# A change to a kernel

A Trainium2 kernel in raw Bass. Each change is traced through the code before it is run; then its result is given, and at the end why.

## The inputs

From the reference program:

~~~python
kernel_name = 'mk_adaln_ffn_d1_seqx_r2_54912a'
_drawn_inputs = setup_inputs
def setup_inputs(seed: int=0):
    np.random.seed(seed)
    _w = jnp.asarray
    def _rec_inputs():
        import jax
        import jax.numpy as jnp
        _rk = jax.random.key(seed)
        x = -7.109e-05 + 0.9999 * jax.random.normal(jax.random.fold_in(_rk, 1), (8, 512, 512), jnp.float32)
        _lenS = 512 - jax.random.randint(jax.random.fold_in(_rk, 7), (8,), 0, max(1, 512 // 4) + 1, jnp.int32)
        _lenS2 = 512 - jax.random.randint(jax.random.fold_in(_rk, 8), (8,), 0, max(1, 512 // 4) + 1, jnp.int32)
        cond_512 = 0.0061147 + 1.02565 * jax.random.normal(jax.random.fold_in(_rk, 11), (8, 256), jnp.float32)
        return (x, cond_512)
    x, cond_512 = _rec_inputs()
    def _L0_cond_setup():
        import jax, jax.numpy as jnp
        import numpy as np
        W_DIM = 256
        CLAMP = 256.0
        key = jax.random.key(seed)
        ks = jax.random.split(key, 6)
        B, L, C = (8, 4096, 512)
        return {'x': jax.random.normal(ks[0], (B, L, C), dtype=jnp.float32), 'w': jax.random.normal(ks[1], (B, W_DIM), dtype=jnp.float32), 'weight': jax.random.normal(ks[2], (C, C), dtype=jnp.float32), 'bias': jax.random.normal(ks[3], (C,), dtype=jnp.float32), 'affine_w': jax.random.normal(ks[4], (C, W_DIM), dtype=jnp.float32), 'affine_b': jnp.ones((C,), dtype=jnp.float32)}
    _L0_cond_all = _L0_cond_setup()
    _L0_cond_in = {k: v for k, v in _L0_cond_all.items() if k in ('weight', 'bias', 'affine_w', 'affine_b')}
    del _L0_cond_all
    def _L0_ffn_setup():
        import jax, jax.numpy as jnp
        import numpy as np
        from math import ceil
        CAPACITY_FACTOR = 2.0
        MIN_CAPACITY = 4
        key = jax.random.key(seed)
        ks = jax.random.split(key, 4)
        B, S, D, Di, E = (4, 1024, 512, 2048, 8)
        x = jax.random.normal(ks[0], (B, S, D), dtype=jnp.float32)
        Wr = jax.random.normal(ks[1], (D, E), dtype=jnp.float32) * D ** (-0.5)
        W1 = jax.random.normal(ks[2], (E, D, Di), dtype=jnp.float32) * D ** (-0.5)
        b1 = jnp.zeros((E, Di), dtype=jnp.float32)
        W2 = jax.random.normal(ks[3], (E, Di, D), dtype=jnp.float32) * Di ** (-0.5)
        b2 = jnp.zeros((E, D), dtype=jnp.float32)
        return {'x': x, 'Wr': Wr, 'W1': W1, 'b1': b1, 'W2': W2, 'b2': b2}
    _L0_ffn_all = _L0_ffn_setup()
    _L0_ffn_in = {k: v for k, v in _L0_ffn_all.items() if k in ('Wr', 'W1', 'b1', 'W2', 'b2')}
    del _L0_ffn_all
    return {'x': x, 'cond_512': cond_512, 'L0_cond_weight': _L0_cond_in['weight'], 'L0_cond_bias': _L0_cond_in['bias'], 'L0_cond_affine_w': _L0_cond_in['affine_w'], 'L0_cond_affine_b': _L0_cond_in['affine_b'], 'L0_ffn_Wr': _L0_ffn_in['Wr'], 'L0_ffn_W1': _L0_ffn_in['W1'], 'L0_ffn_b1': _L0_ffn_in['b1'], 'L0_ffn_W2': _L0_ffn_in['W2'], 'L0_ffn_b2': _L0_ffn_in['b2']}
def setup_inputs(seed=0):
    import zlib
    import numpy as np
    out = dict(_drawn_inputs(seed))
    spreads = {'L0_cond_affine_b': (1.0, 0.2), 'L0_ffn_b1': (0.0, 0.272), 'L0_ffn_b2': (0.0, 0.1)}
    factors = {}
    for name, (base, spread) in spreads.items():
        noise = np.random.default_rng([zlib.crc32(name.encode()), seed]).standard_normal(out[name].shape)
        drawn = base * np.exp(spread * noise) if base else spread * noise
        out[name] = jnp.asarray(drawn.astype(out[name].dtype))
    for name, factor in factors.items():
        out[name] = (out[name] * factor).astype(out[name].dtype)
    return out
~~~

## The kernel

This version passes the check below. Parts that the changes do not touch are left out, as marked.

~~~python
import concourse.bass as bass
from concourse import mybir
from contextlib import ExitStack
def adaln_moe_kernel(nc, xT, x, condT, WT, biasT, affWT, affbT, WrT, W1, b1T, W2, b2, out):
    f32 = mybir.dt.float32
    f32r = mybir.dt.float32r
    bf16 = mybir.dt.bfloat16
    i32 = mybir.dt.int32
    u32 = mybir.dt.uint32
    u16 = mybir.dt.uint16
    ALU = mybir.AluOpType
    ACT = mybir.ActivationFunctionType
    AX = mybir.AxisListType
    NB = 8
    NT = 32
    E = 8
# ... lines 17 to 24 left out
    with ctx:
        def sb(name, shape, dt):
            return ctx.enter_context(nc.sbuf_tensor(name, shape, dt))
        def sem(name):
            return ctx.enter_context(nc.semaphore(name))
# ... lines 30 to 49 left out
        OH0 = at("OH0", 16, [128, 4, 8, 128], bf16)
# ... lines 51 to 59 left out
        YH = at("YH", 32, [128, 4, 512], f32r)
        YL = at("YL", 40, [128, 4, 512], f32r)
# ... lines 62 to 68 left out
        RH = sb("RH", [128, 5, NT, 8], bf16)
        HM = sb("HM", [128, NT, 8], bf16)
        S = sb("S", [128, NT, E], f32)
# ... lines 72 to 76 left out
        io128 = sb("io128", [128, 128], f32)
# ... lines 78 to 90 left out
        RW = sb("RW", [128, 4, 2 * E], f32r)
# ... lines 92 to 100 left out
        mx = sb("mx", [128, 4], f32)
        lg = sb("lg", [128, 4, E], f32)
        ex = sb("ex", [128, 4, E], f32)
        sm = sb("sm", [128, 4], f32)
        rs = sb("rs", [128, 4], f32)
# ... lines 106 to 108 left out
        sa = YL[:, 2, 0:256]
        sbq = YL[:, 3, 0:256]
        sr = WSQ[:, 2, 0:2 * NT].rearrange("p (e t) -> p e t", e=2)
        sr2 = WSQ[:, 2, 256:256 + 2 * NT].rearrange("p (e t) -> p e t", e=2)
        XW = XF[:, :, :].rearrange("p a n -> p (a n)")
        taken = [0]
        def early(dims, dt):
# ... lines 116 to 118 left out
            words = (n + 1) // 2 if dt == bf16 else n
            v = XW[:, taken[0]:taken[0] + words]
            taken[0] += words
# ... lines 122 to 126 left out
        sty2 = early([4, NB], f32)
        dv = early([4, NB], f32)
        dsq = early([4, NB], f32)
        dr = early([4, NB], f32)
        de = early([4, NB], f32)
        Jm = early([128], i32)
        slo0 = early([NT], i32)
        shi0 = early([NT], i32)
# ... lines 135 to 138 left out
        S0 = sb("S0", [128, NT], f32)[:, :]
        ge0 = early([7, NT], bf16)
        cnt0 = early([7], bf16)
        mge = early([2, NT], bf16)
        sc0 = early([2 * NT], f32)
        sw0 = early([2, NT], f32)
        sl0 = early([NT], i32)
# ... lines 146 to 150 left out
        iot = sb("iot", [128, 128, 8], bf16)
        io8 = sb("io8", [128, 8, NT], bf16)
        HM0 = HM[:, :, :].rearrange("p t h -> p (t h)").rearrange("p (h t) -> p h t", h=8)
        RH0 = RH[:, :, :, :].rearrange("p v t h -> p (v t h)").rearrange("p (v h t) -> p v h t", v=5, h=8)
        OHT = OH0[:, :, :, :].rearrange("p q k n -> p q (k n)").rearrange("p q (n k) -> p q n k", k=8)
        V = sb("V", [128, 5, 2, NT], bf16)
        slb = sb("slb", [128, NT], bf16)
        shb = sb("shb", [128, NT], bf16)
# ... lines 159 to 161 left out
        Pt = ctx.enter_context(nc.psum_tensor("Pt", [128, 4, 512], f32))
        BB = [BBt[:, i, :] for i in range(4)]
        TB, IB = Pt[:, 0, :], Pt[:, 1, :]
        AB = [Pt[:, 2, :], Pt[:, 3, :]]
# ... lines 166 to 171 left out
        def planes(b, h, c):
            return YP[b % 2][:, :, 4 * h + c, :]
        def words(b, c):
            return YT[b % 2][:, c, :].bitcast(u16).rearrange("p (t n h) -> p t n h", t=4, h=2)
# ... lines 176 to 233 left out
        s_yh = sem("s_yh")
        s_yl = sem("s_yl")
        s_wr = sem("s_wr")
        s_idr = sem("s_idr")
        s_lg = sem("s_lg")
        s_ex = sem("s_ex")
        s_S = sem("s_S")
        s_pu = sem("s_pu")
        s_pl = sem("s_pl")
        s_rt = [sem(f"s_rt{i}") for i in range(4)]
        s_rp = sem("s_rp")
        s_l1 = sem("s_l1")
        s_lt = sem("s_lt")
# ... lines 247 to 249 left out
        s_hm = sem("s_hm")
# ... lines 251 to 266 left out
        s_R = sem("s_R")
        s_oh = sem("s_oh")
# ... lines 269 to 323 left out
        def _(eng):
# ... lines 325 to 356 left out
            def load_b2(e):
                eng.dma_start(B2[:, e % 2, :], b2[e:e + 1, :].broadcast_to([128, 512])).then_inc(s_b2[e % 2], 16)
# ... lines 359 to 363 left out
            def y_rows(b):
                eng.wait_ge(s_pu, 4 * (b + 1))
                eng.wait_ge(s_pl, 4 * (b + 1))
# ... lines 367 to 376 left out
            for b in range(2, NB):
# ... lines 378 to 383 left out
            for b in (NB - 3, NB - 2):
                y_rows(b)
                y_store(b)
            y_rows(NB - 1)
            y_store(NB - 1)
# ... lines 389 to 429 left out
        def _(eng):
# ... lines 431 to 435 left out
            eng.iota(io128[:, :], pattern=[[1, 128]], base=0, channel_multiplier=0,
                     allow_small_or_imprecise_dtypes=True).then_inc(s_cst, 1)
            eng.iota(Jt[:, :], pattern=[[1, 128]], base=128, channel_multiplier=-1).then_inc(s_cst, 1)
            eng.iota(V[:, 0, :, :], pattern=[[0, 2 * NT]], base=0, channel_multiplier=1,
                     allow_small_or_imprecise_dtypes=True).then_inc(s_cst, 1)
            eng.iota(V[:, 1, :, :], pattern=[[0, 2], [128, NT]], base=0, channel_multiplier=0,
# ... lines 442 to 444 left out
            eng.affine_select(out=PS[:, :], in_=PS[:, :], compare_op=ALU.not_equal, fill=1.0,
                              base=0, pattern=[[-1, E]], channel_multiplier=1).then_inc(s_p, 1)
            eng.wait_ge(s_p, 3)
            eng.affine_select(out=PS[:, :], in_=PS[:, :], compare_op=ALU.not_equal, fill=1.0,
                              base=-E, pattern=[[-1, E]], channel_multiplier=1).then_inc(s_cst, 1)
# ... lines 450 to 456 left out
            eng.iota(iot[:, :, :], pattern=[[1, 128], [0, 8]], base=0, channel_multiplier=0,
                     allow_small_or_imprecise_dtypes=True).then_inc(s_cst, 1)
            eng.iota(io8[:, :, :], pattern=[[1, 8], [0, NT]], base=0, channel_multiplier=0,
# ... lines 460 to 466 left out
            Sf = S[:, :, 0:2].rearrange("p t e -> p e t")
            eng.iota(VS[:, :, :, 0], pattern=[[128, NT], [0, E]], base=0, channel_multiplier=1)
            eng.wait_ge(s_S, NB)
            for t in range(4):
                eng.wait_ge(s_rt[t], 16 * (NB - 1))
            eng.tensor_copy(V[:, 2, :, :], Sf).then_inc(s_p, 1)
            eng.wait_ge(s_p, 6)
            eng.tensor_tensor(sr, Sf, V[:, 2, :, :], ALU.subtract).then_inc(s_p, 1)
            eng.wait_ge(s_p, 7)
            eng.tensor_copy(V[:, 3, :, :], sr).then_inc(s_p, 1)
            eng.wait_ge(s_p, 8)
            eng.tensor_tensor(sr2, sr, V[:, 3, :, :], ALU.subtract).then_inc(s_p, 1)
            eng.wait_ge(s_p, 9)
            eng.tensor_copy(V[:, 4, :, :], sr2).then_inc(s_V, 1)
# ... lines 481 to 486 left out
            def slot_rows(e):
                for t in range(NT):
# ... lines 489 to 491 left out
                eng.wait_ge(s_tab, 16 * NT * (e - 1))
# ... lines 493 to 504 left out
            def scatter(k, e, c, src):
                eng.wait_ge(s_ob, k + 1)
                eng.indirect_dma_start(
                    out[:, :], bass.IndirectOffsetOnAxis(token(e, c), 0),
                    src, None,
                    compute_op=ALU.add).then_inc(s_sc, 16)
# ... lines 511 to 515 left out
            eng.tensor_copy(VS[:, :, :, 1].bitcast(f32), S[:, :, :]).then_inc(s_vs, 1)
# ... lines 517 to 538 left out
        def _(eng):
            def xm_hi(b, cs):
# ... lines 541 to 543 left out
                for c in cs:
                    eng.activation(XC[:, b % 2, 0, c, :], XB[b % 2][:, c, :], ACT.Copy,
                                   scale=sty[:, c, b:b + 1]).then_inc(s_xmh, 1)
            def evac(b, o):
                eng.wait_ge(s_cp, 4 * b + o + 1)
                if b >= 2:
                    eng.wait_ge(s_yl, 4 * (b - 1))
                eng.activation(YT[b % 2][:, o, :], BB[o][:, :], ACT.Identity,
                               scale=dco[:, o, b:b + 1], bias=biasc[:, o:o + 1]).then_inc(s_ce, 1)
            def y_hi(b, c):
# ... lines 554 to 556 left out
                eng.activation(YH[:, c, :], YT[b % 2][:, c, :], ACT.Copy).then_inc(s_yh, 1)
            def upper(b, c):
# ... lines 559 to 562 left out
                eng.activation(planes(b, 0, c), words(b, c)[:, :, :, 1], ACT.Copy).then_inc(s_pu, 1)
            def l1(b):
                eng.wait_ge(s_rp, b + 1)
                if b:
                    eng.wait_ge(s_lt, b)
                eng.activation(L1[:, :], (TB, IB)[b % 2][0:2 * E, :], ACT.Copy).then_inc(s_l1, 1)
            def exps(b):
                eng.wait_ge(s_lg, b + 1)
                eng.activation(ex[:, :, :], lg[:, :, :], ACT.Exp).then_inc(s_ex, 1)
            for c in range(4):
                eng.wait_ge(s_wt[c], 16)
                eng.activation(wt(0, c), WTraw[:, c, :], ACT.Copy).then_inc(s_wth, 1)
                eng.wait_ge(s_sty, c + 1)
                eng.wait_ge(s_x0[c], 16)
                eng.activation(XC[:, 0, 0, c, :], XB[0][:, c, :], ACT.Copy,
# ... lines 578 to 581 left out
            eng.activation(RW[:, :, 0:E], wr[:, :, :], ACT.Copy).then_inc(s_wr, 1)
            eng.wait_ge(s_id, 1)
            eng.activation(IR[:, :], ident[:, :], ACT.Copy).then_inc(s_idr, 1)
# ... lines 585 to 588 left out
            for b in range(NB):
# ... lines 590 to 594 left out
                if b:
                    l1(b - 1)
                if 0 < b < NB - 1:
                    xm_hi(b + 1, (0, 1))
                evac(b, 2)
                if b == 0:
                    evac(b, 3)
                for c in range(3):
                    y_hi(b, c)
                if 0 < b < NB - 1:
                    xm_hi(b + 1, (2, 3))
                if b:
                    exps(b - 1)
                    evac(b, 3)
# ... lines 609 to 618 stand in the diff
                    eng.wait_ge(s_A, i - 2)
                eng.activation(W1S[:, i % 3, 0, :], W1R[:, i % 3, :], ACT.Copy).then_inc(s_w1h, 1)
            def w2_hi(i):
                eng.wait_ge(s_raw2[i % 3], 16 * (i // 3 + 1))
                if i >= 3:
                    eng.wait_ge(s_B, i - 2)
                elif i < 3:
                    eng.wait_ge(s_cp, 4 * NB)
                eng.activation(W2S[:, i % 3, 0, :], W2R[:, i % 3, :], ACT.Copy).then_inc(s_w2h, 1)
            def x_upper(r):
                eng.wait_ge(s_xt[r % 4], 16 * (r // 4 + 1))
# ... lines 630 to 636 left out
                eng.activation(halves(r)[:, :, 1], XU[:, r % 4, 0:4, :].rearrange("p c n -> p (c n)"),
                               ACT.Copy).then_inc(s_it, 1)
            def x_hi(n):
# ... lines 640 to 642 left out
                eng.activation(XT0[n // 4][:, 0, :, 128 * t:128 * t + 128],
                               XF[:, n % 2, :].rearrange("p (c n) -> p c n", c=4), ACT.Copy).then_inc(s_xh, 1)
            def xp_hi(M):
# ... lines 646 to 655 left out
                eng.activation(XT[:, 0:3, 0, :, q], XFB[:, 1:4, :].rearrange("p b (k n) -> p b k n", k=2),
                               ACT.Copy).then_inc(s_xhr, 1)
                eng.wait_ge(s_T, M + 1)
                eng.activation(XT[:, 3:7, 0, :, q], TT4[:, :, :].rearrange("p b (k n) -> p b k n", k=2),
                               ACT.Copy).then_inc(s_xht, 1)
            def hi_raw(g):
                n, u = g // 8, g + 8 * (g // 8)
                eng.wait_ge(s_raw[u % 3], 32 * (u // 3 + 1))
                if g == 0:
                    eng.wait_ge(s_cp, 4 * NB)
# ... lines 666 to 673 left out
                eng.activation(wslot(g)[:, 0, 0:3, :], RAW[:, u % 3, 1:4, :], ACT.Copy).then_inc(s_whr, 1)
            def hi_S(g):
# ... lines 676 to 678 left out
                eng.activation(wslot(g)[:, 0, 3:7, :], ST[:, :, :], ACT.Copy).then_inc(s_whs, 1)
            def copy_p1(g):
# ... lines 681 to 683 left out
                eng.activation(P1C, (Pt, BBt)[g % 2][:, PA, :], ACT.Copy).then_inc(s_cp1, 1)
            def hidden_bias(j):
                return b1[:, NJ + j:NJ + j + 1]
            def gelu_db(g):
# ... lines 688 to 691 left out
                eng.activation(H[:, j % 16, :].rearrange("p (a n) -> p a n", a=2), (Pt, BBt)[g % 2][:, PB:PD + 1, :],
                               ACT.Gelu, bias=hidden_bias(j)).then_inc(s_gdb, 1)
            def gelu_ca(g):
# ... lines 695 to 697 left out
                eng.activation(H[:, j % 16, :].rearrange("p (a n) -> p a n", a=2), (Pt, BBt)[g % 2][:, PC:PA + 1:3, :],
                               ACT.Gelu, bias=hidden_bias(j)).then_inc(s_gca, 1)
            def chunk_hi(jj):
# ... lines 701 to 709 left out
                eng.activation(wk(jj)[:, 0, :], RAW[:, u % 3, :, :].rearrange("p b n -> p (b n)")
                               [:, 512 * (j % 2):512 * (j % 2) + 512], ACT.Copy).then_inc(s_v2h, 1)
                eng.wait_ge(s_gdb, 8 * n + j // 2 + 1)
                eng.wait_ge(s_gca, 8 * n + j // 2 + 1)
                eng.activation(hslot(j)[:, 0, :], H[:, j, :], ACT.Copy).then_inc(s_hh, 1)
            def tail_hi(j):
                eng.wait_ge(s_hlo, 16 * (NX - 1) + j + 1)
                eng.activation(hk(j)[:, 0, :], H[:, j, 384:512], ACT.Copy).then_inc(s_th, 1)
            def gated_bias(n, t):
# ... lines 719 to 725 left out
                eng.activation(bg(n, t), B2[:, e % 2, :], ACT.Copy, scale=gate(e, t)).then_inc(s_bg, 1)
# ... lines 727 to 759 left out
            for t in range(4):
                eng.activation(BG0[:, t, :], B2[:, 0, :], ACT.Copy, scale=G[:, 0, 4 + t:5 + t]).then_inc(s_bg, 1)
# ... lines 762 to 797 left out
        def _(eng):
            chain = [0]
            def link(ins):
                chain[0] += 1
                ins.then_inc(s_v, 1)
                eng.wait_ge(s_v, chain[0])
            eng.wait_ge(s_c["aff"], 48)
            def style(c):
                eng.wait_ge(s_sp, c + 1)
                eng.scalar_tensor_tensor(sty[:, c, :], (TB, IB, *AB)[c][:, 0:8], 1.0 / 16.0,
                                         affb[:, c:c + 1].broadcast_to([128, NB]), ALU.mult, ALU.add).then_inc(s_sty, 1)
            def xm_lo_chunk(b, c):
                eng.wait_ge(s_xmh, 4 * b + c + 1)
                eng.scalar_tensor_tensor(XC[:, b % 2, 1, c, :], XB[b % 2][:, c, :], sty[:, c, b:b + 1],
                                         asf(XC[:, b % 2, 0, c, :]), ALU.mult, ALU.subtract).then_inc(s_xml, 1)
            for c in range(4):
# ... lines 814 to 817 left out
                eng.tensor_tensor(wt(1, c), WTraw[:, c, :], asf(wt(0, c)), ALU.subtract).then_inc(s_wtl, 1)
# ... lines 819 to 824 left out
                if c == 0:
                    eng.tensor_tensor(sty2[:, :, :], sty[:, :, :], sty[:, :, :], ALU.mult).then_inc(s_sty, 1)
# ... lines 827 to 832 left out
            link(eng.tensor_scalar(Jm[:, :], Jt[:, :], 7, None, ALU.bitwise_and))
            link(eng.tensor_scalar(BO[:, :], Jm[:, :], 0.0, None, ALU.is_equal))
            link(eng.scalar_tensor_tensor(TRI[:, :], Jt[:, :], 128.0, BO[:, :], ALU.is_gt, ALU.mult))
            link(eng.tensor_scalar(BOS[:, :], BO[:, :], 2.0 ** 64, None, ALU.mult))
            eng.tensor_scalar(DT[:, :], Jt[:, :], 128.0, -1.0, ALU.is_lt, ALU.mult)
# ... lines 838 to 841 left out
            link(last)
            eng.wait_ge(s_wr, 1)
            eng.tensor_tensor(RW[:, :, E:2 * E], wr[:, :, :], asf(RW[:, :, 0:E]),
                              ALU.subtract).then_inc(s_wr, 1)
            eng.wait_ge(s_dp, 16)
            eng.tensor_scalar(dv[:, :, :], TB[:, 0:32].rearrange("p (c b) -> p c b", c=4), 1e-8, None,
                              ALU.add).then_inc(s_dvv, 1)
            eng.wait_ge(s_dsq, 1)
            link(eng.reciprocal(dr[:, :, :], dsq[:, :, :]))
            link(eng.tensor_tensor(de[:, :, :], dv[:, :, :], dr[:, :, :], ALU.mult))
            link(eng.tensor_tensor(de[:, :, :], de[:, :, :], dr[:, :, :], ALU.mult))
            link(eng.tensor_scalar(de[:, :, :], de[:, :, :], -0.5, 1.5, ALU.mult, ALU.add))
            eng.tensor_tensor(dco[:, :, :], dr[:, :, :], de[:, :, :], ALU.mult).then_inc(s_dco, 1)
# ... lines 855 to 858 left out
            def y_lo(b, c):
                eng.wait_ge(s_yh, 4 * b + c + 1)
                eng.tensor_tensor(YL[:, c, :], YT[b % 2][:, c, :], asf(YH[:, c, :]),
                                  ALU.subtract).then_inc(s_yl, 1)
            def lower(b, c):
                if b >= 2 and c == 0:
                    for t in range(4):
                        eng.wait_ge(s_rt[t], 16 * (b - 1))
                eng.wait_ge(s_cl, 4 * b + c + 1)
                eng.tensor_copy(planes(b, 1, c), words(b, c)[:, :, :, 0]).then_inc(s_pl, 1)
            def softmax(q):
                eng.wait_ge(s_lt, q + 1)
                lt = AB[q % 2][:, 0:4 * E].rearrange("p (t e) -> p t e", t=4)
                link(eng.tensor_reduce(mx[:, :], lt, AX.X, ALU.max))
                if q:
                    eng.wait_ge(s_ex, q)
                eng.tensor_tensor(lg[:, :, :], lt, mx[:, :, None].broadcast_to([128, 4, E]),
                                  ALU.subtract).then_inc(s_lg, 1)
                eng.wait_ge(s_ex, q + 1)
                link(eng.tensor_reduce(sm[:, :], ex[:, :, :], AX.X, ALU.add))
                link(eng.reciprocal(rs[:, :], sm[:, :]))
                eng.tensor_tensor(S[:, 4 * q:4 * q + 4, :], ex[:, :, :],
                                  rs[:, :, None].broadcast_to([128, 4, E]), ALU.mult).then_inc(s_S, 1)
            for b in range(NB):
                clip(b, 0)
                if b:
                    lower(b - 1, 2)
                    lower(b - 1, 3)
                clip(b, 1)
                if 0 < b < NB - 1:
                    xm_lo(b + 1, (0, 1))
                clip(b, 2)
                if b == 0:
                    clip(b, 3)
                for c in range(3):
                    y_lo(b, c)
                if 0 < b < NB - 1:
                    xm_lo(b + 1, (2, 3))
                if b:
# ... lines 898 to 911 stand in the diff
                                       C0f[:, 1:8, None].broadcast_to([128, 7, NT]), ALU.is_ge))
                with nc.allow_low_precision(reason="counts up to 32 are exact"):
                    eng.tensor_reduce(cnt0[:, :], ge0[:, :, :], AX.X, ALU.add).then_inc(s_cnt0, 1)
                eng.tensor_tensor(CN[:, :, :], C0[:, :, None].broadcast_to([128, 8, 8]),
                                  TT[:, m + 1:m + 2, :].broadcast_to([128, 8, 8]), ALU.bitwise_or).then_inc(s_v, 1)
                chain[0] += 1
                eng.wait_ge(s_pc0, m + 1)
                eng.wait_ge(s_v, chain[0])
                link(eng.tensor_tensor(CNf[:, 1:8, :], (IB, AB[0])[m % 2][:, 0:7, None].broadcast_to([128, 7, 8]),
                                       CNf[:, 1:8, :], ALU.min))
                link(eng.tensor_reduce(C0f, CNf.rearrange("p i j -> p j i"), AX.X, ALU.max))
            eng.tensor_scalar(mge[:, 0, :], S0, C0f[:, 0:1], None, ALU.is_gt)
            eng.tensor_scalar(mge[:, 1, :], S0, C0f[:, 0:1], None, ALU.is_equal).then_inc(s_m0, 1)
            eng.wait_ge(s_rk0, 1)
            tot, rk = AB[1][:, 0:2 * NT], AB[1][:, 2 * NT:4 * NT]
            link(eng.tensor_tensor_scan(sc0[:, :], tot, sw0.rearrange("p k t -> p (k t)"), 0.0, ALU.add, ALU.add))
            link(eng.tensor_tensor(sw0[:, :, :].rearrange("p k t -> p (k t)"), sc0[:, :], rk, ALU.add))
            link(eng.tensor_tensor(sw0[:, :, :], sw0[:, :, :], mge[:, :, :], ALU.mult))
            link(eng.scalar_tensor_tensor(sl0[:, :], sw0[:, 0, :], -1.0, sw0[:, 1, :], ALU.add, ALU.add))
            eng.tensor_scalar(slo0[:, :], sl0[:, :], 127, None, ALU.bitwise_and)
            link(eng.tensor_scalar(shi0[:, :], sl0[:, :], 7, None, ALU.arith_shift_right))
            eng.tensor_copy(shb[:, :], shi0[:, :])
            link(eng.tensor_copy(slb[:, :], slo0[:, :]))
            candf, cnextf = cand[:, :].bitcast(f32), cnext[:, :, :].bitcast(f32)
            def prepare():
# ... lines 937 to 939 left out
                link(eng.tensor_copy(S2[:, :], TB[:, 0:256]))
                link(eng.tensor_copy(S2h.bitcast(u16), S2[:, :].bitcast(u16)[:, 1::2]))
            def count(n):
                step = 1 << (28 - 2 * n)
                fine = step < 1 << 16
                for k in range(1, 4):
                    dst = (junk, sg, se)[k - 1]
                    last = eng.tensor_scalar(dst if fine else dst[:, 0:128].bitcast(bf16), S2[:, :] if fine else S2h, candf[:, k:k + 1], None, ALU.is_ge, ALU.add,
# ... lines 948 to 953 left out
            def select(n):
                eng.wait_ge(s_pc, n + 1)
                eng.wait_ge(s_v, chain[0])
                link(eng.tensor_tensor(cnextf[:, 1:4, :], (IB, TB)[n % 2][:, 0:3, None].broadcast_to([128, 3, 4]),
                                       cnextf[:, 1:4, :], ALU.min))
                link(eng.tensor_reduce(candf, cnextf.rearrange("p i j -> p j i"), AX.X, ALU.max))
            thr = candf[:, 0:1]
            def ranks():
                for h in range(2):
                    q = slice(128 * h, 128 * h + 128)
                    eng.tensor_scalar(mg[:, q], S2[:, q], thr, None, ALU.is_gt, ALU.add, accum_out=r1[:, h:h + 1])
                    last = eng.tensor_scalar(me[:, q], S2[:, q], thr, None, ALU.is_equal, ALU.add,
# ... lines 966 to 968 left out
                for h in range(2):
                    q = slice(128 * h, 128 * h + 128)
                    eng.tensor_tensor_scan(sg[:, q], mg[:, q], mg[:, q], 0.0, ALU.add, ALU.max)
                    last = eng.tensor_tensor_scan(se[:, q], me[:, q], me[:, q], 0.0, ALU.add, ALU.max)
                link(last)
            def offsets():
                eng.wait_ge(s_off, 1)
                for h in range(2):
                    q = slice(128 * h, 128 * h + 128)
                    eng.scalar_tensor_tensor(sa[:, q], sg[:, q], IB[:, h:h + 1], mg[:, q], ALU.add, ALU.mult)
                    eng.scalar_tensor_tensor(sbq[:, q], se[:, q], IB[:, 2 + h:3 + h], me[:, q],
                                             ALU.add, ALU.mult).then_inc(s_slot, 1)
            def slots():
                eng.wait_ge(s_slt, 1)
                bits = TB[:, 0:256].bitcast(i32)
                link(eng.tensor_scalar(slot[:, :, :].rearrange("p t e -> p (t e)").bitcast(i32), bits, 0x7FFFFF, None,
# ... lines 985 to 987 left out
                link(eng.tensor_scalar(shi0[:, :], mine, 7, None, ALU.arith_shift_right))
                eng.tensor_copy(shb[:, :], shi0[:, :])
                eng.tensor_copy(slb[:, :], slo0[:, :]).then_inc(s_sl, 1)
            def search(i):
                if 2 <= i <= 14:
                    select(i - 1)
                    count(i)
                if i == 15:
                    select(14)
                    ranks()
                if i == 16:
                    offsets()
                if i == 17:
                    slots()
            def build_rhs(e):
# ... lines 1003 to 1017 stand in the diff
                with nc.allow_low_precision(reason="token numbers below 4096 are exact"):
                    eng.tensor_reduce(idx[:, e, :], v[:, :, 0:2], AX.X, ALU.add).then_inc(s_idx, 1)
# ... lines 1020 to 1026 stand in the diff
                eng.tensor_tensor(W1S[:, i % 3, 1, :], W1R[:, i % 3, :], asf(W1S[:, i % 3, 0, :]),
                                  ALU.subtract).then_inc(s_w1l, 1)
            def w2_lo(i):
                eng.wait_ge(s_w2h, i + 1)
                eng.tensor_tensor(W2S[:, i % 3, 1, :], W2R[:, i % 3, :], asf(W2S[:, i % 3, 0, :]),
                                  ALU.subtract).then_inc(s_w2l, 1)
            def x_lower(r):
                eng.wait_ge(s_xt[r % 4], 16 * (r // 4 + 1))
                if r < 10:
                    if r >= 2:
                        eng.wait_ge(s_xh, r - 1)
# ... lines 1038 to 1044 left out
            def x_lo(n):
                eng.wait_ge(s_xh, n + 1)
                q = slice(128 * (n % 4), 128 * (n % 4) + 128)
                eng.tensor_tensor(XT0[n // 4][:, 1, :, q], XF[:, n % 2, :].rearrange("p (c n) -> p c n", c=4),
                                  asf(XT0[n // 4][:, 0, :, q]), ALU.subtract).then_inc(s_xl, 1)
            def xp_sums(M):
# ... lines 1051 to 1055 left out
                link(eng.tensor_tensor(TT4[:, 0:2, :], XFB[:, 0:1, :].broadcast_to([128, 2, 256]), XFB[:, 1:3, :],
                                       ALU.subtract))
                link(eng.tensor_tensor(TT4[:, 2, :], XFB[:, 1, :], TT4[:, 1, :], ALU.subtract))
                eng.tensor_tensor(TT4[:, 3, :], XFB[:, 3, :], TT4[:, 2, :], ALU.subtract).then_inc(s_T, 1)
            def xp_lo(M):
                q = slice(128 * (M % 4), 128 * (M % 4) + 128)
                eng.wait_ge(s_xhr, M + 1)
                eng.tensor_tensor(XT[:, 0:3, 1, :, q], XFB[:, 1:4, :].rearrange("p b (k n) -> p b k n", k=2),
                                  asf(XT[:, 0:3, 0, :, q]), ALU.subtract).then_inc(s_xlr, 1)
                eng.wait_ge(s_xht, M + 1)
                eng.wait_ge(s_T, M + 1)
                eng.tensor_tensor(XT[:, 3:7, 1, :, q], TT4[:, :, :].rearrange("p b (k n) -> p b k n", k=2),
                                  asf(XT[:, 3:7, 0, :, q]), ALU.subtract).then_inc(s_xlt, 1)
            def sums(g):
# ... lines 1070 to 1078 left out
                eng.tensor_tensor(ST[:, 0, :], r[:, 0, :], r[:, 1, :], ALU.add).then_inc(s_v, 1)
                eng.tensor_tensor(ST[:, 2, :], r[:, 0, :], r[:, 2, :], ALU.subtract)
                eng.wait_ge(s_v, first)
                link(eng.tensor_tensor(ST[:, 1, :], ST[:, 0, :], r[:, 2, :], ALU.subtract))
                eng.tensor_tensor(ST[:, 3, :], r[:, 3, :], ST[:, 1, :], ALU.subtract).then_inc(s_sS, 1)
            def lo_raw(g):
                u = g + 8 * (g // 8)
                eng.wait_ge(s_whr, g + 1)
                eng.tensor_tensor(wslot(g)[:, 1, 0:3, :], RAW[:, u % 3, 1:4, :], asf(wslot(g)[:, 0, 0:3, :]),
                                  ALU.subtract).then_inc(s_wlr, 1)
            def lo_S(g):
                eng.wait_ge(s_whs, g + 1)
                eng.wait_ge(s_sS, g + 1)
                eng.tensor_tensor(wslot(g)[:, 1, 3:7, :], ST[:, :, :], asf(wslot(g)[:, 0, 3:7, :]),
                                  ALU.subtract).then_inc(s_wls, 1)
            def banks(g):
                return (Pt, BBt)[g % 2]
            def u2(g):
                eng.wait_ge(s_cp1, g + 1)
                eng.wait_ge(s_P[6], g + 1)
                eng.tensor_tensor(U2(g), banks(g)[:, PB, :], P1C, ALU.add).then_inc(s_u2, 1)
            def u3(g):
                eng.wait_ge(s_P[7], g + 1)
                eng.tensor_tensor(U3, banks(g)[:, PB, :], P1C, ALU.add).then_inc(s_u3, 1)
            def c22_c21(g):
                eng.wait_ge(s_P[4], g + 1)
                eng.wait_ge(s_u3, g + 1)
                eng.tensor_tensor(banks(g)[:, PB:PD + 1, :], banks(g)[:, PC:PD + 1:2, :],
                                  U3[:, None, :].broadcast_to([128, 2, 512]), ALU.add).then_inc(s_cc, 1)
            def c12(g):
                eng.wait_ge(s_P[3], g + 1)
                eng.wait_ge(s_u2, g + 1)
                eng.tensor_tensor(banks(g)[:, PC, :], banks(g)[:, PC, :], U2(g), ALU.add).then_inc(s_c12, 1)
            def chunk_lo(jj):
# ... lines 1113 to 1115 left out
                eng.tensor_tensor(wk(jj)[:, 1, :], RAW[:, u % 3, :, :].rearrange("p b n -> p (b n)")
                                  [:, 512 * (j % 2):512 * (j % 2) + 512], asf(wk(jj)[:, 0, :]),
                                  ALU.subtract).then_inc(s_v2l, 1)
                eng.wait_ge(s_hh, jj + 1)
                eng.tensor_tensor(hslot(j)[:, 1, :], H[:, j, :], asf(hslot(j)[:, 0, :]),
                                  ALU.subtract).then_inc(s_hlo, 1)
            def tail_lo(j):
                eng.wait_ge(s_th, j + 1)
                eng.tensor_tensor(hk(j)[:, 1, :], H[:, j, 384:512], asf(hk(j)[:, 0, :]),
                                  ALU.subtract).then_inc(s_tl, 1)
            def evac(n, t):
# ... lines 1127 to 1129 left out
                eng.scalar_tensor_tensor(ob(n, t), (Pt, BBt)[t // 4][:, t % 4, :], gate(e, t),
                                         bg(n, t), ALU.mult, ALU.add).then_inc(s_ob, 1)
            def evac_add():
                eng.wait_ge(s_b2[0], 16)
                for t in range(4):
# ... lines 1135 to 1138 left out
                    eng.tensor_tensor(OB[:, t, :], BB[t][:, :], B2[:, 0, :], ALU.add).then_inc(s_ev, 1)
            def evac_mul(t):
                eng.wait_ge(s_imc, 1)
                eng.wait_ge(s_ev, t + 1)
                eng.tensor_scalar(OB[:, t, :], OB[:, t, :], G[:, 0, t:t + 1], None, ALU.mult).then_inc(s_ob, 1)
            def evac_second(t):
# ... lines 1145 to 1151 left out
                eng.scalar_tensor_tensor(OB[:, t, :], BB[t][:, :], G[:, 0, 4 + t:5 + t], BG0[:, t, :],
                                         ALU.mult, ALU.add).then_inc(s_ob, 1)
# ... lines 1154 to 1164 left out
            for i in range(NBLK):
# ... lines 1166 to 1169 left out
                eng.tensor_tensor(HS[:, i % 3, 1, :], HF[:, i % 2, :], asf(HS[:, i % 3, 0, :]),
                                  ALU.subtract).then_inc(s_hl, 1)
                search(i)
                if i == NJ + 1:
                    evac_add()
                if i == NJ + 2:
                    for t in range(4):
                        evac_mul(t)
                for t in range(4):
                    if i == x_block(t) + 1:
                        x_lo(4 + t)
                for t in range(4):
                    if i == x_block(t):
                        x_lower(4 + t)
# ... lines 1184 to 1191 stand in the diff
                    x_lower(i - 16)
                    x_lower(i - 15)
                    xp_sums((i - 24) // 2)
                if i >= 25 and i % 2 == 1:
                    xp_lo((i - 25) // 2)
            sums(0)
            lo_raw(0)
            lo_S(0)
            for t in range(4):
                evac_second(t)
            for n in range(NX):
# ... lines 1203 to 1244 left out
        def _(eng):
            mm = nc.tensor.matmul
            eng.wait_ge(s_c["aff"], 48)
            for c in range(4):
                for k in range(2):
                    last = mm((TB, IB, *AB)[c][:, 0:8], AWT[:, k, 128 * c:128 * c + 128], cT[:, k, :],
# ... lines 1251 to 1253 left out
            for n in range(3):
                mm(BB[0][:, 0:128], ident[:, :], ident[:, :], start=True, stop=True)
            def demod(n):
# ... lines 1257 to 1260 left out
                mm(TB[:, 8 * o:8 * o + 8], WSQ[:, c, 128 * o:128 * o + 128], sty2[:, c, :],
                   start=(c == 0), stop=(c == 3)).then_inc(s_dp, 1)
            def cond(b, o, cs):
                if b and cs[0] == 0:
                    eng.wait_ge(s_ce, 4 * (b - 1) + o + 1)
                for c in cs:
# ... lines 1267 to 1269 left out
                    for n, (a, d) in enumerate(((0, 0), (0, 1), (1, 0))):
                        last = mm(BB[o][:, :], wt(a, c)[:, 128 * o:128 * o + 128], XC[:, b % 2, d, c, :],
# ... lines 1272 to 1274 left out
            def cond0():
                for c in range(4):
# ... lines 1277 to 1279 left out
                    for o in range(4):
                        for n, (a, d) in enumerate(((0, 0), (0, 1), (1, 0))):
                            last = mm(BB[o][:, :], wt(a, c)[:, 128 * o:128 * o + 128], XC[:, 0, d, c, :],
# ... lines 1283 to 1287 left out
                            last.then_inc(s_cp, 1)
            def router(b):
                if b == 0:
                    eng.wait_ge(s_wr, 2)
                    eng.wait_ge(s_dvv, 1)
                if b >= 2:
                    eng.wait_ge(s_l1, b - 1)
                for c in range(4):
                    eng.wait_ge(s_yh, 4 * b + c + 1)
                    eng.wait_ge(s_yl, 4 * b + c + 1)
                    for n, Y in enumerate((YH, YL)):
# ... lines 1299 to 1304 stand in the diff
                if b >= 2:
                    eng.wait_ge(s_lg, b - 1)
                eng.wait_ge(s_l1, b + 1)
                for t in range(4):
                    last = mm(AB[b % 2][:, E * t:E * t + E], L1[:, 128 * t:128 * t + 128], PS[:, :],
                              start=True, stop=True)
                last.then_inc(s_lt, 1)
            cond0()
            for b in range(1, NB):
                cond(b, 0, (0, 1, 2, 3))
                cond(b, 1, (0, 1, 2, 3))
                router(b - 1)
# ... lines 1317 to 1324 stand in the diff
                eng.wait_ge(s_cnt0, m + 1)
                mm(pc, OS[:, :], cnt0[:, :], start=False, stop=True).then_inc(s_pc0, 1)
            eng.wait_ge(s_m0, 1)
            mk = mge[:, :, :].rearrange("p k t -> p (k t)")
            mm(AB[1][:, 0:2 * NT], ON[:, :], mk, start=True, stop=True)
            mm(AB[1][:, 2 * NT:4 * NT], DT[:, :], mk, start=True, stop=True).then_inc(s_rk0, 1)
            def to_rows():
                for h in range(2):
                    last = nc.tensor.transpose(TB[:, 128 * h:128 * h + 128],
                                               S[:, 16 * h:16 * h + 16, :].rearrange("p t e -> p (t e)"),
                                               ident[:, :])
                last.then_inc(s_s2t, 1)
            def count(n):
                if n == 0:
                    eng.wait_ge(s_imc, 1)
                pc = (IB, TB)[n % 2][:, 0:3]
                mm(pc, BOS[:, :], KCB[:, :], start=True, stop=False)
                eng.wait_ge(s_cnt, n + 1)
                mm(pc, BOS[:, :], cnt[:, :], start=False, stop=True).then_inc(s_pc, 1)
            def offsets():
                eng.wait_ge(s_rr, 1)
                mm(IB[:, 0:4], TRI[:, :], r1[:, 0:4], start=True, stop=False)
                mm(IB[:, 1:4:2], BO[:, :], r1[:, 0:4:2], start=False, stop=False)
                mm(IB[:, 2:4], BO[:, :], r1[:, 0:1].broadcast_to([128, 2]), start=False, stop=False)
                mm(IB[:, 2:4], BO[:, :], r1[:, 1:2].broadcast_to([128, 2]), start=False, stop=True).then_inc(s_off, 1)
            def slots():
                for h in range(2):
                    for n in range(2):
                        mm(TB[:, 128 * h:128 * h + 128], ones[:, :], kmag[:, n, :], start=(n == 0), stop=False)
                    eng.wait_ge(s_slot, h + 1)
                    for n, v in enumerate((sa, sbq)):
                        last = mm(TB[:, 128 * h:128 * h + 128], v[:, 128 * h:128 * h + 128], IR[:, :],
# ... lines 1357 to 1359 left out
                if 3 <= i <= 15:
                    count(i - 1)
                if i == 16:
                    offsets()
                if i == 17:
                    slots()
            def lists(e, q):
                if q == 0:
                    eng.wait_ge(s_R, e + 1)
                    if e:
                        eng.wait_ge(s_imc, e)
# ... lines 1371 to 1377 stand in the diff
                for q in range(4):
                    lists(e, q)
            def A(i):
                u = i // NJ
                if i % NJ == 0:
                    eng.wait_ge(s_xh, 4 * u + 4)
                    eng.wait_ge(s_xl, 4 * u + 4)
                if i >= 2:
                    eng.wait_ge(s_g, i - 1)
                eng.wait_ge(s_w1h, i + 1)
                eng.wait_ge(s_w1l, i + 1)
                for c in range(4):
                    for n, (a, d) in enumerate(((0, 0), (0, 1), (1, 0))):
                        last = mm(AB[i % 2][:, :], W1S[:, i % 3, a, 128 * c:128 * c + 128], XT0[u][:, d, c, :],
                                  start=(c == 0 and n == 0), stop=(c == 3 and n == 2))
                last.then_inc(s_A, 1)
            def A_pair(i, t):
# ... lines 1395 to 1399 left out
                for n, (c, a, d) in enumerate(order):
                    if n == 8:
                        eng.wait_ge(s_xl, t + 2)
                    last = mm(AB[i][:, q], W1S[:, i, a, 128 * c:128 * c + 128], XT0[0][:, d, c, q],
# ... lines 1404 to 1406 left out
            def B_last():
# ... lines 1408 to 1412 left out
                for t in range(4):
                    for i in (NBLK - 2, NBLK - 1):
                        for n, (a, d) in enumerate(((0, 0), (0, 1), (1, 0))):
                            last = mm(BB[t][:, :], HS[:, i % 3, a, 128 * t:128 * t + 128], W2S[:, i % 3, d, :],
# ... lines 1417 to 1420 left out
            def B(i):
# ... lines 1422 to 1426 left out
                for t in range(4):
                    if j == 0 and u:
                        eng.wait_ge(s_ev, 4 * (u - 1) + t + 1)
                    for n, (a, d) in enumerate(((0, 0), (0, 1), (1, 0))):
                        last = mm(BB[t][:, :], HS[:, i % 3, a, 128 * t:128 * t + 128], W2S[:, i % 3, d, :],
# ... lines 1432 to 1435 left out
            def product(g, i, bank, begins):
                w, b = PROD[i]
                for k in range(2):
                    for m, (a, d) in enumerate(((0, 0), (0, 1), (1, 0))):
                        last = mm((Pt, BBt)[g % 2][:, bank, :], wslot(g)[:, a, w, 128 * k:128 * k + 128],
# ... lines 1441 to 1479 left out
            def chunk(jj, tiles):
# ... lines 1481 to 1485 left out
                for t in tiles:
# ... lines 1487 to 1489 left out
                    for m, (a, d) in enumerate(((0, 0), (0, 1), (1, 0))):
                        last = mm((Pt, BBt)[t // 4][:, t % 4, :], hslot(j)[:, a, hcol(t):hcol(t) + 128],
# ... lines 1492 to 1496 left out
            def last_tile(j):
                eng.wait_ge(s_tl, j + 1)
                for m, (a, d) in enumerate(((0, 0), (0, 1), (1, 0))):
                    last = mm(BBt[:, 3, :], hk(j)[:, a, :], wk(16 * (NX - 1) + j)[:, d, :],
# ... lines 1501 to 1508 left out
            for n in range(14):
                mm(AB[0][:, :], IR[:, :], YH[:, n % 4, :], start=True, stop=True)
# ... lines 1511 to 1578 left out
~~~

## The check

Each version is built for the chip and then run in the instruction-level simulator with its race detector on. The run must end, and the outputs must be finite and agree with the reference within bounds. A version can fail by a data race, a semaphore race, a deadlock, NaN or inf, wrong values, a read of memory that it has not written, or a refusal by the build. The simulator fills memory that was never written with NaN and refuses most reads of bytes that still belong to an earlier tile. The race detector takes semaphore waits and drains, with what follows from them, as order. Queue order serves between TensorE's matmuls and transposes, except in the row-tile case below; on another engine it does not order a compute instruction's write after an earlier compute instruction's read, whatever the distance. It also counts as data races, when nothing orders them, two engines on one PSUM bank and 32-partition quadrant, reads included; two matmuls from different row tiles of one tiling mode into one bank and quadrant; and two Pool instructions in which different Q7 cores both read or both write the same 16 partitions, the cores being counted from each operand's start partition. A wait on an engine's compute instruction covers its earlier compute instructions. Most reads of SBUF or PSUM bytes last written under another tensor's name are refused, padding included.

## Change 1, to the kernel above

~~~diff
--- before.py
+++ after.py
@@ -609,10 +609,11 @@
                 y_hi(b, 3)
                 upper(b, 0)
                 upper(b, 1)
-            l1(NB - 1)
             upper(NB - 1, 2)
             upper(NB - 1, 3)
             exps(NB - 1)
+            for c in range(4):
+                eng.activation(planes(NB - 1, 1, c), words(NB - 1, c)[:, :, :, 0], ACT.Copy).then_inc(s_pl, 1)
             def w1_hi(i):
                 eng.wait_ge(s_raw1[i % 3], 16 * (i // 3 + 1))
                 if i >= 3:
@@ -898,14 +899,25 @@
                     softmax(b - 1)
                     clip(b, 3)
                 y_lo(b, 3)
-                lower(b, 0)
-                lower(b, 1)
-            lower(NB - 1, 2)
-            lower(NB - 1, 3)
+                if b < NB - 1:
+                    lower(b, 0)
+                    lower(b, 1)
             eng.tensor_copy(C0[:, :], TT[:, 0, :])
-            softmax(NB - 1)
-            eng.wait_ge(s_S, NB)
-            link(eng.tensor_copy(S0, S[:, :, 0]))
+            eng.wait_ge(s_S, NB - 1)
+            eng.tensor_copy(S0[:, 0:NT - 4], S[:, 0:NT - 4, 0])
+            eng.wait_ge(s_ex, NB - 1)
+            eng.wait_ge(s_lt, NB)
+            link(eng.tensor_tensor(lg[:, :, :], Pt[:, :, 16:16 + E], Pt[:, :, 16 + E:16 + 2 * E], ALU.add))
+            link(eng.tensor_reduce(mx[:, :], lg[:, :, :], AX.X, ALU.max))
+            eng.tensor_tensor(lg[:, :, :], lg[:, :, :], mx[:, :, None].broadcast_to([128, 4, E]),
+                              ALU.subtract).then_inc(s_lg, 1)
+            eng.wait_ge(s_ex, NB)
+            link(eng.tensor_reduce(sm[:, :], ex[:, :, :], AX.X, ALU.add))
+            link(eng.reciprocal(rs[:, :], sm[:, :]))
+            last = eng.tensor_tensor(S0[:, NT - 4:NT], ex[:, :, 0], rs[:, :], ALU.mult)
+            eng.tensor_tensor(S[:, NT - 4:NT, :], ex[:, :, :],
+                              rs[:, :, None].broadcast_to([128, 4, E]), ALU.mult).then_inc(s_S, 1)
+            link(last)
             C0f, CNf = C0[:, :].bitcast(f32), CN[:, :, :].bitcast(f32)
             for m in range(10):
                 link(eng.tensor_tensor(ge0[:, :, :], S0[:, None, :].broadcast_to([128, 7, NT]),
@@ -1003,15 +1015,26 @@
                 if e:
                     eng.wait_ge(s_sl, 1)
                     eng.wait_ge(s_im, 4)
-                eng.tensor_tensor(HM0, shb[:, None, :].broadcast_to([128, 8, NT]), io8[:, :, :],
-                                  ALU.is_equal).then_inc(s_hm, 1)
+                    eng.tensor_tensor(HM[:, :, :], shb[:, :, None].broadcast_to([128, NT, 8]),
+                                      io128[:, None, 0:8].broadcast_to([128, NT, 8]), ALU.is_equal).then_inc(s_hm, 1)
+                else:
+                    eng.tensor_tensor(HM0, shb[:, None, :].broadcast_to([128, 8, NT]), io8[:, :, :],
+                                      ALU.is_equal).then_inc(s_hm, 1)
                 eng.wait_ge(s_V, 1)
                 eng.wait_ge(s_hm, e + 1)
-                eng.tensor_tensor(RH0, V[:, :, e:e + 1, :].broadcast_to([128, 5, 8, NT]),
-                                  HM0[:, None, :, :].broadcast_to([128, 5, 8, NT]), ALU.mult).then_inc(s_R, 1)
-            def build_oh(q):
-                eng.tensor_tensor(OHT[:, q, :, :], slb[:, None, 8 * q:8 * q + 8].broadcast_to([128, 128, 8]),
-                                  iot[:, :, :], ALU.is_equal).then_inc(s_oh, 1)
+                if e:
+                    eng.tensor_tensor(RH[:, :, :, :], V[:, :, 1, :, None].broadcast_to([128, 5, NT, 8]),
+                                      HM[:, None, :, :].broadcast_to([128, 5, NT, 8]), ALU.mult).then_inc(s_R, 1)
+                else:
+                    eng.tensor_tensor(RH0, V[:, :, 0:1, :].broadcast_to([128, 5, 8, NT]),
+                                      HM0[:, None, :, :].broadcast_to([128, 5, 8, NT]), ALU.mult).then_inc(s_R, 1)
+            def build_oh(e, q):
+                if e:
+                    eng.tensor_tensor(OH0[:, q, :, :], slb[:, 8 * q:8 * q + 8, None].broadcast_to([128, 8, 128]),
+                                      io128[:, None, :].broadcast_to([128, 8, 128]), ALU.is_equal).then_inc(s_oh, 1)
+                else:
+                    eng.tensor_tensor(OHT[:, q, :, :], slb[:, None, 8 * q:8 * q + 8].broadcast_to([128, 128, 8]),
+                                      iot[:, :, :], ALU.is_equal).then_inc(s_oh, 1)
             def finish_idx(e):
                 eng.wait_ge(s_im, 4 * e + 4)
                 v = IB[:, 0:40].rearrange("p (v h) -> p h v", v=5)
@@ -1020,7 +1043,7 @@
                 eng.tensor_reduce(G[:, e, :], v[:, :, 2:5], AX.X, ALU.add).then_inc(s_imc, 1)
             build_rhs(0)
             for q in range(4):
-                build_oh(q)
+                build_oh(0, q)
             finish_idx(0)
             def w1_lo(i):
                 eng.wait_ge(s_w1h, i + 1)
@@ -1184,8 +1207,8 @@
                 if i == 18:
                     build_rhs(1)
                 if i in (19, 20):
-                    build_oh(2 * (i - 19))
-                    build_oh(2 * (i - 19) + 1)
+                    build_oh(1, 2 * (i - 19))
+                    build_oh(1, 2 * (i - 19) + 1)
                 if i == 22:
                     finish_idx(1)
                 if i >= 24 and i % 2 == 0:
@@ -1299,6 +1322,19 @@
                         last = mm((TB, IB)[b % 2][0:2 * E, :], RW[:, c, :], Y[:, c, :],
                                   start=(c == 0 and n == 0), stop=(c == 3 and n == 1))
                 last.then_inc(s_rp, 1)
+            def logits():
+                b = NB - 1
+                eng.wait_ge(s_l1, b)
+                eng.wait_ge(s_lg, b)
+                for c in range(4):
+                    eng.wait_ge(s_yh, 4 * b + c + 1)
+                    for n, Y in enumerate((YH, YL)):
+                        if n:
+                            eng.wait_ge(s_yl, 4 * b + c + 1)
+                        for t in range(4):
+                            last = mm(Pt[:, t, 16:16 + 2 * E], Y[:, c, 128 * t:128 * t + 128], RW[:, c, :],
+                                      start=(c == 0 and n == 0), stop=(c == 3 and n == 1))
+                last.then_inc(s_lt, 1)
             def router_t(b):
                 if b == 0:
                     eng.wait_ge(s_cst, 16)
@@ -1317,8 +1353,7 @@
                 cond(b, 2, (0, 1, 2, 3))
                 router_t(b - 1)
                 cond(b, 3, (0, 1, 2, 3))
-            router(NB - 1)
-            router_t(NB - 1)
+            logits()
             for m in range(10):
                 pc = (IB, AB[0])[m % 2][:, 0:7]
                 mm(pc, OS[:, :], KC0[:, :], start=True, stop=False)
@@ -1371,7 +1406,8 @@
                 eng.wait_ge(s_oh, 4 * e + q + 1)
                 for k in range(8):
                     t = 8 * q + k
-                    last = mm(IB[:, 0:40].rearrange("p (v h) -> p v h", v=5), OHT[:, q, :, k], RH0[:, :, :, t],
+                    hot, rhs = (OH0[:, q, k, :], RH[:, :, t, :]) if e else (OHT[:, q, :, k], RH0[:, :, :, t])
+                    last = mm(IB[:, 0:40].rearrange("p (v h) -> p v h", v=5), hot, rhs,
                               start=(t == 0), stop=(t == NT - 1))
                 last.then_inc(s_im, 1)
             def all_lists(e):
~~~

### Trace

1. Hunks in order.
 - ACT, `@@ -609`: drops `l1(NB - 1)`. Adds four Copy activations writing `planes(7, 1, c)` from `words(7, c)[..., 0]`, each incrementing `s_pl`.
 - Vector, `@@ -898`: `lower` is skipped for b=7. `softmax(7)` becomes an inline form that adds two slices of all four `Pt` banks. `S0` is filled in two parts. Touches `lg`, `mx`, `ex`, `sm`, `rs`, `S`, `s_lg`, `s_S`, `s_lt`, `s_ex`.
 - Vector, `@@ -1003`: `build_rhs(1)` and `build_oh(1, q)` use the natural layouts of `HM`, `RH`, `OH0`; e=0 is unchanged. `@@ -1020` and `@@ -1184` change the calls.
 - PE, `@@ -1299`: new `logits()` writes `Pt[:, t, 16:32]`. `@@ -1317`: it replaces `router(7)` and `router_t(7)`. `@@ -1371`: `lists` picks operands by e.

2. `s_pl` now has two incrementing engines. Can a wait for 28 in `y_rows(6)` be met by ACT's increments? Vector gives 4 per batch for b=0..6; `lower(6, 2)` and `lower(6, 3)` run in trip b=7, so its total is 28. ACT's four come after `exps(7)`, which waits `s_lg >= 8`. The eighth `s_lg` increment is Vector's new subtract, later on that engine than `lower(6, 3)`, and linked waits stand between. So 28 is reached before ACT adds any, and 32 needs all of ACT's. Closed.

3. Do the ACT copies have the waits that `lower(7, 0)` carried? That helper waited `s_rt[t] >= 96` and `s_cl`. On ACT, `upper(7, 0..3)` precede the copies, and they read the same `words` and write the same `YP[1]`. The wait lines of `upper` are left out, so this rests on them. The u16 halves stay below 2^24, so fp32 conversion is exact. Overlays of `YT` or `YP` by later buffers are also in left-out lines.

4. Semaphore totals after removing `l1(7)`, `router(7)` and `router_t(7)`: `s_rp` and `s_l1` end at 7. `logits` waits `s_l1 >= 7`, given by `l1(6)`. `s_lt` gets 7 from `router_t(0..6)` and 1 from `logits`, so Vector's `s_lt >= 8` is reachable. `s_lg >= 7` in `logits` comes from `softmax(6)` in trip b=7, which needs nothing of PE past `router_t(6)`. The `s_yh` and `s_yl` waits reach 32 through `y_hi(7, 3)` on ACT and `y_lo(7, 3)`, and Vector issues the latter before its `s_lt >= 8` wait. No cycle among printed lines.

5. `logits` on PE: each `mm` has stationary `Y` [128,128] and moving `RW[:, c, :]` [128,16], with output [128,16] in its own bank t. `start` is true once per bank, at c=0, n=0, so four open groups sit in four banks and no `first_mm` clears another's bits. Earlier readers of those banks: `l1(5)` and `l1(6)` on TB/IB are covered by `s_l1 >= 7`; `softmax(5)` and `softmax(6)` on AB by `s_lg >= 7`. Writes into the banks are ordered after their former readers. Closed on entry.

6. What about the other side: who writes those banks while Vector reads them? Vector does `eng.wait_ge(s_lt, NB)`, then `eng.tensor_tensor(lg, Pt[:, :, 16:16 + E], Pt[:, :, 16 + E:16 + 2 * E], ALU.add)`, reading banks 0 to 3 on all 128 partitions. PE's next instruction after `logits()` is trip m=0: `pc = (IB, AB[0])[0][:, 0:7]`, then `mm(pc, OS[:, :], KC0[:, :], start=True, stop=False)`. `IB` is `Pt[:, 1, :]`. The printed lines put no wait between the last `logits` matmul and this one; `eng.wait_ge(s_cnt0, m + 1)` comes only after it.

7. Does something else order them? The read depends on the `s_lt` increment of the last `logits` matmul, so it begins after that completes. PE meanwhile issues the `KC0` matmul straight away. Nothing from Vector after the read is awaited by PE before that write: the first such signal is `s_cnt0 >= 1`, on the second matmul of m=0. Columns 0:7 and 16:32 are disjoint, but the Trainium skill's PSUM page says a TensorE write and a VectorE read collide per bank × quadrant, whatever columns are used. So bank 1, all four quadrants, has an unordered write and read.

8. Was this safe before the change? The old `softmax(7)` read `AB[1]`, bank 3. The old reader of IB was `l1(7)`, and `router_t(7)` waited `s_l1 >= 8` before the m loop. So the m=0 write into IB followed its last reader. The change moved a Vector read into bank 1 and removed that protection. Trip m=1 writes `AB[0]`, bank 2, but only after `s_cnt0 >= 1`, which follows the linked add; that trip is fine. `AB[1]` is written after `s_m0`, also fine. The single unprotected access is m=0.

9. Is the new add legal? Both tensor inputs lie in PSUM. The Trainium skill's PSUM page says a VectorE instruction may take at most one such input, and that a second is read as zeros with no error reported. If that were modelled, the logits of the last 512 tokens would lose the `RW` low half, which could move a routing choice. The skill does not say that the builder refuses it, so a build refusal is possible but unsupported.

10. The rest of the Vector part. `S0[:, 0:28]` is copied after `s_S >= 7`, and `S0[:, 28:32]` comes from `ex[:, :, 0] * rs`. `link(last)` attaches its increment to the S0 product and waits for it before `ge0`. `lg` is rewritten only after `s_ex >= 7`, so `exps(6)` has read it. `mx`, `sm` and `rs` are linked. Every byte of `S0` is written first. Closed.

11. The e=1 layouts: `HM` [128,32,8] compares `shb` with `io128[:, 0:8]`, values 0..7; `RH[:, v, t, h]` is V times HM; `OH0[:, q, k, :]` compares `slb` column 8q+k with 0..127. `lists(1, q)` uses `OH0[:, q, k, :]` and `RH[:, :, t, :]` with t=8q+k, matching. The e=0 views stay paired. The old readers of these buffers are covered by `eng.wait_ge(s_im, 4)`. Closed.

12. Weighing: the bank 1 conflict of steps 6 to 8 follows from printed lines on every schedule, since no wait chain exists, and it is met before any output is compared. The two-PSUM add ranks second, as a possible refusal or wrong value. The forecast is a data race on `Pt` bank 1 between Vector's logit add and PE's m=0 `KC0` matmul.

Verdict before the run: it fails with a data race (chance of passing: 4 in 100).

### Result

The version was refused by the build.

~~~text
AssertionError: tensor_tensor: in0 and in1 cannot both be in PSUM; an instruction reads at most one non-scalar input from PSUM (copy one to SBUF first)
  line 1612, in kernel: adaln_moe_kernel(nc, out=out, **args)
  line 798, in adaln_moe_kernel: @block.vector
  line 910, in _: link(eng.tensor_tensor(lg[:, :, :], Pt[:, :, 16:16 + E], Pt[:, :, 16 + E:16 + 2 * E], ALU.add))
~~~

## Trying a fix

Step 9 found it: in0 `Pt[:, :, 16:16 + E]` and in1 `Pt[:, :, 16 + E:16 + 2 * E]` both lie in PSUM, at line 910. One half needs an SBUF copy. The bank 1 race of steps 6 to 8 also needs a PE wait after the read.

~~~diff
--- before.py
+++ after.py
@@ -908,5 +908,6 @@
             eng.wait_ge(s_ex, NB - 1)
             eng.wait_ge(s_lt, NB)
-            link(eng.tensor_tensor(lg[:, :, :], Pt[:, :, 16:16 + E], Pt[:, :, 16 + E:16 + 2 * E], ALU.add))
+            link(eng.tensor_copy(lg[:, :, :], Pt[:, :, 16 + E:16 + 2 * E]))
+            link(eng.tensor_tensor(lg[:, :, :], Pt[:, :, 16:16 + E], lg[:, :, :], ALU.add))
             link(eng.tensor_reduce(mx[:, :], lg[:, :, :], AX.X, ALU.max))
             eng.tensor_tensor(lg[:, :, :], lg[:, :, :], mx[:, :, None].broadcast_to([128, 4, E]),
@@ -1355,4 +1356,5 @@
                 cond(b, 3, (0, 1, 2, 3))
             logits()
+            eng.wait_ge(s_lg, NB)
             for m in range(10):
                 pc = (IB, AB[0])[m % 2][:, 0:7]
~~~

The add keeps one PSUM input, and the linked copy fills `lg` after `s_ex >= 7`. PE's `s_lg >= 8` comes from the subtract, which follows both PSUM reads, so the m=0 write is ordered. That increment needs only `logits()` and earlier work, so no cycle forms; `link` counts its own increments. The remaining risk is an overlay of `YT` or `YP` in left-out lines, read and written later by the new ACT copies. Passing is likely. Chance of passing: 82 in 100.

The patched version passed the check.

The run confirms the two hunks together; neither was tested alone, and the patched version was not run on a chip. The copy cures the refusal, and the change is kept whole. The wait on `s_lg` gives up an overlap: PE's first `KC0` matmul now follows Vector's logit reads and its subtract. That the bank 1 pair would have been reported is not shown. The forecast's overlay risk was a guess at left-out lines.

## Why change 1 failed

The deciding rule is that a VectorE instruction may take at most one non-scalar input from PSUM; the Trainium skill's PSUM page states the limit, and the builder asserts it while it constructs the instruction, so no ordering of engines plays a part. Before the change, `softmax(7)` passed `lt`, its only PSUM tensor, beside `mx` in SBUF. The low half of `RW` was then summed by `router_t` through `PS` on PE.

On a chip. The build refuses this version, so no program exists and nothing reaches a chip.

The trace in hindsight. Step 9 met the real fault and left its outcome open, calling a refusal "possible but unsupported". It gave that outcome too little weight. The check lists "a refusal by the build", and a rule stated per instruction can be tested from the operands alone, before any schedule exists.

Step 12 then ranked the race of steps 6 to 8 as met first. A refusal precedes every run, so even a certain race comes second. The race reasoning itself agrees with the code: `mm(pc, OS[:, :], KC0[:, :], start=True, stop=False)` at m=0 writes bank 1 with no wait after `logits()`, and the patched version adds `eng.wait_ge(s_lg, NB)` there. The patched version therefore has neither fault.

To carry over. When a change gives a VectorE instruction an input in PSUM, check that at most one of its non-scalar inputs lies there. Rank a breach of that rule ahead of any race, because the build refuses it before anything runs.
